# A longer lead for the max pass, earlier shift transposes in the attention pipeline, and the tail's side work moved to match

A Trainium2 kernel in raw Bass, reviewed for correctness before it was run.

## The reference

~~~python
import numpy as np
import jax
import jax.numpy as jnp
def _softmax(x, axis=-1):
    return jax.nn.softmax(x, axis=axis)
def _gelu(x):
    return jax.nn.gelu(x, approximate=True)
def _silu(x):
    return jax.nn.silu(x)
def _sigmoid(x):
    return jax.nn.sigmoid(x)
def _layernorm(x, axis=-1, eps=1e-05):
    m = jnp.mean(x, axis=axis, keepdims=True)
    v = jnp.var(x, axis=axis, keepdims=True)
    return (x - m) / jnp.sqrt(v + eps)
def _scatter_add(tgt, idx, src, axis=0):
    return tgt.at[idx].add(src)
def _segment_sum(src, seg, n):
    return jax.ops.segment_sum(src, seg, n)
kernel_name = 'mk_hybrid_d1_jaxref_r8_5dcdee'
def setup_inputs(seed: int=0):
    np.random.seed(seed)
    _w = jnp.asarray
    def _L0_attn_a_setup():
        import jax, jax.numpy as jnp
        import numpy as np
        DIM = 128
        H = 16
        HD = DIM // H // 2
        LAMBDA_INIT = 0.8 - 0.6 * float(np.exp(-0.3 * 0))
        EPS = 1e-05
        def _rms_norm(x, w, eps):
            return x * jax.lax.rsqrt(jnp.mean(jnp.square(x), axis=-1, keepdims=True) + eps) * w
        key = jax.random.key(seed)
        ks = jax.random.split(key, 9)
        B, N = (4, 512)
        return {'x': jax.random.normal(ks[0], (B, N, DIM), jnp.float32), 'w_qkv': jax.random.normal(ks[1], (3 * DIM, DIM), jnp.float32) * 0.02, 'w_proj': jax.random.normal(ks[2], (DIM, DIM), jnp.float32) * 0.02, 'b_proj': jnp.zeros((DIM,), jnp.float32), 'lambda_q1': jax.random.normal(ks[3], (HD,), jnp.float32) * 0.1, 'lambda_k1': jax.random.normal(ks[4], (HD,), jnp.float32) * 0.1, 'lambda_q2': jax.random.normal(ks[5], (HD,), jnp.float32) * 0.1, 'lambda_k2': jax.random.normal(ks[6], (HD,), jnp.float32) * 0.1, 'sub_norm_w': jnp.ones((2 * HD,), jnp.float32)}
    _L0_attn_a_in = _L0_attn_a_setup()
    def _L0_attn_b_setup():
        import jax, jax.numpy as jnp
        import numpy as np
        HID = 128
        HEADS = 16
        HEAD_DIM = HID // HEADS
        key = jax.random.key(seed)
        ks = jax.random.split(key, 6)
        N, S = (4, 512)
        scale = 1.0 / np.sqrt(HID)
        return {'x': jax.random.normal(ks[0], (N, S, HID), dtype=jnp.float32), 'Wq': jax.random.normal(ks[1], (HID, HID), dtype=jnp.float32) * scale, 'Wk': jax.random.normal(ks[2], (HID, HID), dtype=jnp.float32) * scale, 'Wv': jax.random.normal(ks[3], (HID, HID), dtype=jnp.float32) * scale, 'Wo': jax.random.normal(ks[4], (HID, HID), dtype=jnp.float32) * scale, 'bo': jnp.zeros((HID,), dtype=jnp.float32)}
    _L0_attn_b_in = _L0_attn_b_setup()
    def _L0_ffn_setup():
        import jax, jax.numpy as jnp
        import numpy as np
        TOP_K = 8
        key = jax.random.key(seed)
        ks = jax.random.split(key, 6)
        B, S, D, F, E = (2, 128, 128, 64, 64)
        x = jax.random.normal(ks[0], (B, S, D), dtype=jnp.float32)
        centroids = jax.random.normal(ks[1], (E, D), dtype=jnp.float32) * 0.05
        expert_biases = jnp.zeros((E,), dtype=jnp.float32)
        Ws_up = jax.random.normal(ks[2], (D, F), dtype=jnp.float32) / np.sqrt(D)
        Ws_down = jax.random.normal(ks[3], (F, D), dtype=jnp.float32) / np.sqrt(F)
        W_up = jax.random.normal(ks[4], (E, D, F), dtype=jnp.float32) / np.sqrt(D)
        W_down = jax.random.normal(ks[5], (E, F, D), dtype=jnp.float32) / np.sqrt(F)
        return {'x': x, 'centroids': centroids, 'expert_biases': expert_biases, 'Ws_up': Ws_up, 'Ws_down': Ws_down, 'W_up': W_up, 'W_down': W_down}
    _L0_ffn_in = _L0_ffn_setup()
    _d = {'L0_attn_a_x': _L0_attn_a_in['x'], 'L0_attn_a_w_qkv': _L0_attn_a_in['w_qkv'], 'L0_attn_a_w_proj': _L0_attn_a_in['w_proj'], 'L0_attn_a_b_proj': _L0_attn_a_in['b_proj'], 'L0_attn_a_lambda_q1': _L0_attn_a_in['lambda_q1'], 'L0_attn_a_lambda_k1': _L0_attn_a_in['lambda_k1'], 'L0_attn_a_lambda_q2': _L0_attn_a_in['lambda_q2'], 'L0_attn_a_lambda_k2': _L0_attn_a_in['lambda_k2'], 'L0_attn_a_sub_norm_w': _L0_attn_a_in['sub_norm_w'], 'L0_attn_b_Wq': _L0_attn_b_in['Wq'], 'L0_attn_b_Wk': _L0_attn_b_in['Wk'], 'L0_attn_b_Wv': _L0_attn_b_in['Wv'], 'L0_attn_b_Wo': _L0_attn_b_in['Wo'], 'L0_attn_b_bo': _L0_attn_b_in['bo'], 'L0_ffn_centroids': _L0_ffn_in['centroids'], 'L0_ffn_expert_biases': _L0_ffn_in['expert_biases'], 'L0_ffn_Ws_up': _L0_ffn_in['Ws_up'], 'L0_ffn_Ws_down': _L0_ffn_in['Ws_down'], 'L0_ffn_W_up': _L0_ffn_in['W_up'], 'L0_ffn_W_down': _L0_ffn_in['W_down']}
    _x0 = _d['L0_attn_a_x']
    _d['L0_attn_a_x'] = jax.random.normal(jax.random.fold_in(jax.random.key(seed), 1), (2, 1024, 128), dtype=_x0.dtype)
    del _x0
    return _d
def reference(L0_attn_a_x, L0_attn_a_w_qkv, L0_attn_a_w_proj, L0_attn_a_b_proj, L0_attn_a_lambda_q1, L0_attn_a_lambda_k1, L0_attn_a_lambda_q2, L0_attn_a_lambda_k2, L0_attn_a_sub_norm_w, L0_attn_b_Wq, L0_attn_b_Wk, L0_attn_b_Wv, L0_attn_b_Wo, L0_attn_b_bo, L0_ffn_centroids, L0_ffn_expert_biases, L0_ffn_Ws_up, L0_ffn_Ws_down, L0_ffn_W_up, L0_ffn_W_down):
    def _L0_attn_a_ref(x, w_qkv, w_proj, b_proj, lambda_q1, lambda_k1, lambda_q2, lambda_k2, sub_norm_w):
        import jax, jax.numpy as jnp
        import numpy as np
        DIM = 128
        H = 16
        HD = DIM // H // 2
        LAMBDA_INIT = 0.8 - 0.6 * float(np.exp(-0.3 * 0))
        EPS = 1e-05
        def _rms_norm(x, w, eps):
            return x * jax.lax.rsqrt(jnp.mean(jnp.square(x), axis=-1, keepdims=True) + eps) * w
        B, N, C = x.shape
        scale = HD ** (-0.5)
        qkv = x @ w_qkv.T
        q, k, v = jnp.split(qkv, 3, axis=-1)
        q = q.reshape(B, N, H, 2, HD)
        k = k.reshape(B, N, H, 2, HD)
        v = v.reshape(B, N, H, 2 * HD)
        lam = jnp.exp(jnp.sum(lambda_q1 * lambda_k1)) - jnp.exp(jnp.sum(lambda_q2 * lambda_k2)) + LAMBDA_INIT
        def sdpa(qi, ki):
            s = jnp.einsum('bnhd,bmhd->bhnm', qi, ki) * scale
            p = jax.nn.softmax(s, axis=-1)
            return jnp.einsum('bhnm,bmhe->bhne', p, v)
        a1 = sdpa(q[:, :, :, 0], k[:, :, :, 0])
        a2 = sdpa(q[:, :, :, 1], k[:, :, :, 1])
        o = a1 - lam * a2
        o = _rms_norm(o, sub_norm_w, EPS) * (1.0 - LAMBDA_INIT)
        o = o.transpose(0, 2, 1, 3).reshape(B, N, C)
        return o @ w_proj.T + b_proj
    def _L0_attn_b_ref(x, Wq, Wk, Wv, Wo, bo):
        import jax, jax.numpy as jnp
        import numpy as np
        HID = 128
        HEADS = 16
        HEAD_DIM = HID // HEADS
        N, S, _ = x.shape
        q = (x @ Wq).reshape(N, S, HEADS, HEAD_DIM)
        k = (x @ Wk).reshape(N, S, HEADS, HEAD_DIM)
        v = (x @ Wv).reshape(N, S, HEADS, HEAD_DIM)
        q = jnp.swapaxes(q, 1, 2)
        k = jnp.swapaxes(k, 1, 2)
        v = jnp.swapaxes(v, 1, 2)
        energy = jnp.einsum('nahd,nbhd->nab', q, k)
        attention = jax.nn.softmax(energy / np.sqrt(HEAD_DIM), axis=2)
        out = jnp.einsum('nab,nbsd->nasd', attention, v)
        out = out.reshape(N, S, HID)
        return out @ Wo + bo
    def _L0_ffn_ref(x, centroids, expert_biases, Ws_up, Ws_down, W_up, W_down):
        import jax, jax.numpy as jnp
        import numpy as np
        TOP_K = 8
        B, S, D = x.shape
        E = centroids.shape[0]
        T = B * S
        xf = x.reshape(T, D)
        shared = jax.nn.silu(xf @ Ws_up) @ Ws_down
        aff = xf @ centroids.T
        biased = aff + expert_biases
        _, idx = jax.lax.top_k(biased, TOP_K)
        sel = jnp.take_along_axis(aff, idx, axis=1)
        w = jax.nn.sigmoid(sel)
        w = w / (jnp.sum(w, axis=-1, keepdims=True) + 1e-08)
        cw = jnp.zeros((T, E), dtype=x.dtype).at[jnp.arange(T)[:, None], idx].add(w)
        h = jax.nn.silu(jnp.einsum('td,edf->etf', xf, W_up))
        y = jnp.einsum('etf,efd->etd', h, W_down)
        routed = jnp.einsum('etd,te->td', y, cw)
        return (shared + routed).reshape(B, S, D)
    x = L0_attn_a_x
    x = x + _L0_attn_a_ref(_layernorm(x, axis=-1), L0_attn_a_w_qkv, L0_attn_a_w_proj, L0_attn_a_b_proj, L0_attn_a_lambda_q1, L0_attn_a_lambda_k1, L0_attn_a_lambda_q2, L0_attn_a_lambda_k2, L0_attn_a_sub_norm_w)
    x = x + _L0_ffn_ref(_layernorm(x, axis=-1), L0_ffn_centroids, L0_ffn_expert_biases, L0_ffn_Ws_up, L0_ffn_Ws_down, L0_ffn_W_up, L0_ffn_W_down)
    x = x + _L0_attn_b_ref(_layernorm(x, axis=-1), L0_attn_b_Wq, L0_attn_b_Wk, L0_attn_b_Wv, L0_attn_b_Wo, L0_attn_b_bo)
    x = x + _L0_ffn_ref(_layernorm(x, axis=-1), L0_ffn_centroids, L0_ffn_expert_biases, L0_ffn_Ws_up, L0_ffn_Ws_down, L0_ffn_W_up, L0_ffn_W_down)
    return x
_drawn_inputs = setup_inputs
def setup_inputs(seed=0):
    import zlib
    import numpy as np
    out = dict(_drawn_inputs(seed))
    spreads = {'L0_attn_a_b_proj': (0.0, 0.1),
     'L0_attn_a_sub_norm_w': (1.0, 0.2),
     'L0_attn_b_bo': (0.0, 0.1),
     'L0_ffn_expert_biases': (0.0, 0.1)}
    factors = {'L0_attn_a_lambda_q1': 8.0,
     'L0_attn_a_lambda_k1': 8.0,
     'L0_attn_a_lambda_q2': 8.0,
     'L0_attn_a_lambda_k2': 8.0}
    for name, (base, spread) in spreads.items():
        noise = np.random.default_rng([zlib.crc32(name.encode()), seed]).standard_normal(out[name].shape)
        drawn = base * np.exp(spread * noise) if base else spread * noise
        out[name] = jnp.asarray(drawn.astype(out[name].dtype))
    for name, factor in factors.items():
        out[name] = (out[name] * factor).astype(out[name].dtype)
    return out
~~~

## The kernel before

This version passed the check below.

Parts that the change does not touch are left out, as marked.

~~~python
from contextlib import ExitStack
import numpy as np
import concourse.bass as bass
from concourse import mybir
F32 = mybir.dt.float32
F32R = mybir.dt.float32r
BF16 = mybir.dt.bfloat16
ALU = mybir.AluOpType
ACT = mybir.ActivationFunctionType
AX_X = mybir.AxisListType.X
P = 128
BATCH, SEQ, DIM = 2, 1024, 128
NT = BATCH * SEQ // P
TB = SEQ // P
TOK = BATCH * SEQ
BANK = 512
NCH = TOK // BANK
SHIFTS = 4 * BANK // P
LN_EPS = 1e-5
HEADS_A = 16
HD_A = DIM // HEADS_A // 2
SUBS = 2 * HEADS_A
R = 4
GPB = SUBS // R
NG = BATCH * GPB
VD = 2 * HD_A
SCALE_A = HD_A ** -0.5
LAMBDA_INIT = 0.8 - 0.6 * float(np.exp(-0.3 * 0))
EPS_A = 1e-5
Q_SLOTS = (0, 0, 0, 1, 2, 1)
K_SLOTS = (2, 1, 0, 0, 0, 1)
STRIP = 32
SLOTS = STRIP // HD_A
SHIFT_SLOT = SLOTS - 1
STACK_WRITES = 16 * 2 * 4
FIRST_LOADS = 16 * 2 * len(Q_SLOTS)
MAX_LOADS = 16 * 2 * R
QPG = 2 * TB
NQ = NG * QPG
LEAD = 11
BODY = 2 * QPG
HEAD_Q = 4
PRING = 4
SCORE_ORDER = (1, 3, 0, 2)
def max_tile(a):
    half, j = a // (2 * TB), a // 2 % TB
    return 2 * (j // 4) + a % 2, 4 * half + j % 4
HEADS_B = 16
HD_B = DIM // HEADS_B
SCALE_B = float(1.0 / np.sqrt(HD_B))
S0 = HEADS_B
S1 = SEQ // S0
E, F, TOPK = 64, 64, 8
PAIRS = E // 2
FULL = PAIRS // 2
WIDES = FULL + 1
LAG = 4
FPLACES = 4
HPLACES = LAG + 1
ZSLOTS = 3
GSLOTS = 3
def max_pass_items():
    index = {}
    for g in range(-LEAD, NQ):
        for key in quad_items(g):
            index[key] = len(index)
    return index
def quad_items(g):
    return [("max", g + LEAD, j) for j in range(2)] if 0 <= g + LEAD < NQ else []
def shift_at(g):
    return (g + 2) // TB if (g + 2) % TB == 0 and 0 <= (g + 2) // TB < 2 * NG else None
ITEM = max_pass_items()
def output_at(g):
    return (g - 10) // TB if g >= 10 and (g - 10) % TB == 0 and (g - 10) // TB < 2 * NG else None
def score_tiles():
    tiles = {}
    for g in range(-LEAD, NQ + 4):
        for p in range(R):
            if 0 <= g < NQ:
                tiles["score", g, p] = len(tiles)
            if p == 1 and output_at(g) is not None:
                tiles["out", output_at(g)] = len(tiles)
            if p == 1 and shift_at(g) is not None:
                tiles["shift", shift_at(g)] = len(tiles)
    return tiles
TILE = score_tiles()
TILE_NAME = list(TILE)
def exps(s, p):
    return R * s + p + 1
DVE_OUT = 2 * NG - 2
def ring_order(names):
    return {n: i for i, n in enumerate(names)}
A_ITEM = ring_order(["wT"] + [("xT", c) for c in range(NCH)] + [("va", c) for c in range(NCH)] + ["centT"])
A_LATE = A_ITEM["va", 0]
def a_bank(n):
    return n % 4 if n < A_LATE else 4 + (n - A_LATE) % 3
UP_PIECES = 8
UP_PARTS = 2 * UP_PIECES
def up_piece(s):
    k = (s - 28) // QPG
    return k if s >= 28 and (s - 28) % QPG == 0 and k < UP_PIECES else None
D_ITEM = ring_order([("qk", j, c) for c in range(NCH) for j in range(2)])
SIDE = {
    NQ - 11: [("heads_T", 0)], NQ - 10: [("proj", 0), ("stats", ("f", 0))], NQ - 9: [("norm", ("f", 0))],
    NQ - 7: [("x_T", ("f", 0))], NQ - 6: [("affinity", 0)], NQ - 5: [("top", 0)], NQ - 4: [("sum", 0)], NQ - 2: [("gate_T", 0)],
    (0, 2): [("heads_T", 1)], (0, 4): [("proj", 1), ("stats", ("f", 1))], (0, 6): [("norm", ("f", 1))],
    (0, 8): [("x_T", ("f", 1))], (0, 9): [("affinity", 1)], (0, 11): [("top", 1)], (0, 13): [("sum", 1)],
    (0, 14): [("heads", 1)], (0, 15): [("gate_T", 1)],
    (1, 2): [("heads_T", 2)], (1, 4): [("proj", 2), ("stats", ("f", 2))], (1, 5): [("y_T", 0), ("stats", ("b", 0))],
    (1, 6): [("norm", ("f", 2))], (1, 7): [("norm", ("b", 0))], (1, 8): [("x_T", ("f", 2))], (1, 9): [("affinity", 2)],
    (1, 10): [("heads_T", 3)], (1, 11): [("x_T", ("b", 0)), ("top", 2)], (1, 12): [("proj", 3), ("stats", ("f", 3))],
    (1, 13): [("sum", 2)], (1, 14): [("norm", ("f", 3))], (1, 15): [("gate_T", 2)],
    (2, 1): [("x_T", ("f", 3))], (2, 4): [("affinity", 3)], (2, 6): [("top", 3)], (2, 7): [("sum", 3)], (2, 8): [("gate_T", 3)],
    (4, 1): [("sum", 5)], (4, 3): [("gate_T", 5)],
    (6, 1): [("sum", 7)], (6, 3): [("gate_T", 7)], (6, 7): [("y_T", 5)],
    (7, 5): [("y_T", 6)],
    (8, 0): [("y_T", 7)],
}
def also(where, *items):
    SIDE[where] = SIDE.get(where, []) + list(items)
for n, b in ((2, 0), (4, 1)):
    c, f = 2 * b + 1, 2 * b + NCH
    also((n, 5), ("y_T", n - 1), ("stats", ("b", c)))
    also((n, 7), ("norm", ("b", c)))
    also((n, 9), ("x_T", ("b", c)))
    also((n, 10), ("gram", b))
    also((n, 11), ("gram_k", b))
    also((n, 12), ("q_k", b))
    also((n, 13), ("energy", b))
    also((n, 14), ("soft_exp", b), ("soft_mix", b))
    also((n, 15), ("mix_T", b))
    also((n, 16), ("v_mix", b))
    also((n + 1, 0), ("v_all", 2 * b))
    also((n + 1, 1), ("v_all", 2 * b + 1), ("mix_out", b))
    also((n + 1, 3), ("mix_back", b))
    also((n + 1, 5), ("out_b", 2 * b), ("stats", ("f", f)))
    also((n + 1, 6), ("out_b", 2 * b + 1), ("stats", ("f", f + 1)))
    also((n + 1, 7), ("y_T", n), ("norm", ("f", f)))
    also((n + 1, 8), ("norm", ("f", f + 1)))
    also((n + 1, 9), ("x_T", ("f", f)))
    if b == 0:
        also((n + 1, 9), ("stats", ("b", 2)))
    also((n + 1, 10), ("affinity", f))
    also((n + 1, 11), ("x_T", ("f", f + 1)))
    if b == 0:
        also((n + 1, 11), ("norm", ("b", 2)))
    also((n + 1, 12), ("top", f))
    if b == 0:
        also((n + 1, 13), ("x_T", ("b", 2)))
    also((n + 1, 13), ("sum", f))
    also((n + 1, 14), ("affinity", f + 1))
    also((n + 1, 15), ("gate_T", f))
    also((n + 1, 16), ("top", f + 1))
def full_before(g):
    n, w = divmod(g, WIDES)
# ... lines 156 to 158 left out
DVE_SIDE = ("proj", "stats", "norm", "y_T", "out_b", "top", "sum")
POOL_SIDE = ("stats", "x_T", "affinity", "top", "sum", "heads")
POOL_BUSY = 6
def works(where, stages):
    return any(st[0] in stages for st in SIDE.get(where, ()))
def low_on_pool(g):
    here = divmod(g + 1, WIDES)
    if not POOL_BUSY <= g < 2 * NCH * WIDES - 5:
        return False
    if works(here, POOL_SIDE) or works(here, ("norm",)) or works(divmod(g + 2, WIDES), ("norm",)):
        return False
    return (works(here, DVE_SIDE) or here[1] % 3 == 0)
def lows_before(g, pool):
    return sum(low_on_pool(k) == pool for k in range(g))
SIDE_STEPS = sorted([k for k in SIDE if isinstance(k, int)]) + sorted([k for k in SIDE if not isinstance(k, int)])
BY_DVE = ("proj", "y_T", "out_b", "gram", "gram_k", "q_k", "energy", "mix_T", "v_mix")
BY_ACT = ("heads_T", "x_T", "affinity", "gate_T", "v_all")
SIDE_ITEMS = [(st, not isinstance(k, int)) for k in SIDE_STEPS for st in SIDE[k] if st[0] in BY_DVE + BY_ACT]
SIDE_ITEM = ring_order([st for st, _ in SIDE_ITEMS])
TAIL_SIDE = [st for st, late in SIDE_ITEMS if not late]
TAIL_ITEMS = sum(not late for _, late in SIDE_ITEMS)
FREED_DVE = ring_order([st for st, late in SIDE_ITEMS if st[0] in BY_DVE or not late])
FREED_ACT = ring_order([st for st, late in SIDE_ITEMS if st[0] in BY_ACT and late])
SIDE_ORDER = [st for st, _ in SIDE_ITEMS]
LN = ring_order([("a", c) for c in range(NCH)] + [st[1] for k in SIDE_STEPS for st in SIDE[k] if st[0] == "stats"])
TAIL_BANK, DOWN_BANK, SIDE_BANK = 1, 6, 7
def score_banks():
    wide, bank = TILE["score", NQ - LEAD + 1, 0], []
    for n in range(len(TILE)):
        bank.append(4 + n % 3 if n < wide else 3 if n == wide else bank[n - 4])
    bank[TILE["out", 2 * NG - 1]] = DOWN_BANK
    before = [max((m for m in range(max(0, n - 8), n) if bank[m] == bank[n]), default=None) for n in range(len(TILE))]
    return bank, before
SCORE_BANK, TILE_BEFORE = score_banks()
def side_bank(item):
    return TAIL_BANK if SIDE_ITEM[item] < TAIL_ITEMS else SIDE_BANK
def bank_before(item):
    n = SIDE_ITEM[item]
    return SIDE_ORDER[n - 1] if n else None
def chunk_of(key):
    return key[1] % NCH
def hybrid_layer(nc, x, w_qkv, w_proj, b_proj, lam_q1, lam_k1, lam_q2, lam_k2, sub_w,
                 w_q, w_k, w_v, w_o, b_o, cent, e_bias, ws_up, ws_down, w_up, w_down, out):
    ctx = ExitStack()
    with ctx:
        used = {}
        def sb(name, shape, dt=F32, where=ctx):
            used[where] = used.get(where, 0) + int(np.prod(shape[1:])) * (2 if dt == BF16 else 4)
            return where.enter_context(nc.sbuf_tensor(name, shape, dt))
        def sem(name):
            return ctx.enter_context(nc.semaphore(name))
        X = sb("X", [P, NT, DIM])
        XC = sb("XC", [P, NT, DIM])
        SQ = sb("SQ", [P, NT, DIM])
        XT = sb("XT", [P, TOK])
        raw = ExitStack()
        RAWU = sb("RAWU", [P, E * F], where=raw); RAWD = sb("RAWD", [P, PAIRS * DIM], where=raw)
        RAWSU = sb("RAWSU", [P, P], where=raw); RAWSD = sb("RAWSD", [P, DIM], where=raw)
        raw.close()
        WUL = sb("WUL", [P, E * F], F32R); WDL = sb("WDL", [P, PAIRS * DIM], F32R)
        WSUL = sb("WSUL", [P, P], F32R); WSDL = sb("WSDL", [P, DIM], F32R)
        WUH = sb("WUH", [P, E * F], F32R); WDH = sb("WDH", [P, PAIRS * DIM], F32R)
        WSUH = sb("WSUH", [P, P], F32R); WSDH = sb("WSDH", [P, DIM], F32R)
        ident = sb("ident", [P, P]); identb = sb("identb", [P, P], BF16)
        WT = sb("WT", [P, 4, DIM])
        CT = sb("CT", [P, E]); WVT = sb("WVT", [P, DIM])
        T8 = sb("T8", [P, HD_B]); H16 = sb("H16", [P, HEADS_B])
        BLK = sb("BLK", [P, DIM])
        WB = sb("WB", [P, 4, DIM])
        BPROJ = sb("BPROJ", [P, DIM]); BO = sb("BO", [P, DIM]); EBIAS = sb("EBIAS", [P, E])
        SUBW = sb("SUBW", [P, 2, VD])
        LAM = sb("LAM", [P, 4, HD_A]); lam_p = sb("lam_p", [P, 2, HD_A]); lam_s = sb("lam_s", [P, 2])
# ... lines 231 to 233 left out
        POWER = sb("POWER", [P, 1]); MINUS = sb("MINUS", [P, 1])
        top8 = sb("top8", [P, 4, TOPK]); wsum = sb("wsum", [P, 4]); wrec = sb("wrec", [P, 4])
        lam_e = sb("lam_e", [P, 2]); neg_lam = sb("neg_lam", [P, 1])
        VALL = XC[:].rearrange("p t c -> p (t c)").rearrange("p (g t v) -> p g t v", g=NG, t=TB)
        O = XT[:].rearrange("p (g t v) -> p g t v", g=NG, t=TB)
        kept = used[ctx]
        prep = ExitStack()
        PARTS = sb("PARTS", [P, 3, 2, TOK], BF16, where=prep)
        R1 = SQ[:].rearrange("p t c -> p (t c)").rearrange("p (j n) -> p j n", j=4)
        WQKV = sb("WQKV", [P, 3, DIM], where=prep); WPRJ = sb("WPRJ", [P, DIM], where=prep); CENT = sb("CENT", [E, DIM], where=prep)
        ZEROS = sb("ZEROS", [P, SEQ], BF16, where=prep); ONES = sb("ONES", [P, SEQ], BF16, where=prep)
        prep.close()
        attn = ExitStack()
        PR = sb("PR", [P, PRING, R, BANK], where=attn)
        KB = sb("KB", [P, 2, SEQ], BF16, where=attn)
        QB = sb("QB", [P, 2, SEQ], BF16, where=attn)
        VG = sb("VG", [P, 2, TB, 2, STRIP], where=attn)
        OTS = sb("OTS", [P, 2, BANK], where=attn)
        SHP = sb("SHP", [P, 2, R, 4, SHIFTS // R], BF16, where=attn)
        SHT = sb("SHT", [4 * SHIFTS, 2, P], BF16, where=attn)
        ZERO = sb("ZERO", [P, SHIFTS], where=attn)
        QA = sb("QA", [P, 2, R // 2, SEQ], BF16, where=attn)
        KA = sb("KA", [P, 2, R // 2, BANK], BF16, where=attn)
        NEGMAX = sb("NEGMAX", [P, 2, SHIFTS], where=attn); SHR = sb("SHR", [P, SHIFTS], where=attn)
        OSB = sb("OSB", [P, 2, 4 * R, VD + 1], where=attn)
        ORC = sb("ORC", [P, 4 * R], where=attn); ORT = sb("ORT", [P, 4 * R], where=attn); TM = sb("TM", [P, 4 * R, VD], where=attn)
        attn.close()
        HF = sb("HF", [P, FPLACES, 2, BANK])
        HH = sb("HH", [P, HPLACES, 2, BANK], F32R); HL = sb("HL", [P, HPLACES, 2, BANK], F32R)
        YS = sb("YS", [P, BANK])
        GRAM = sb("GRAM", [P, DIM]); GK = sb("GK", [P, DIM])
        QK = sb("QK", [P, DIM]); QKR = sb("QKR", [P, HEADS_B])
        EN = sb("EN", [P, HEADS_B]); en_m = sb("en_m", [P, 1]); en_s = sb("en_s", [P, 1]); en_r = sb("en_r", [P, 1])
        MIXT = sb("MIXT", [P, DIM]); MIX = sb("MIX", [P, DIM]); VMIX = sb("VMIX", [P, DIM])
        VP = sb("VP", [P, S0, S1]); RT = sb("RT", [P, SEQ])
# ... lines 269 to 271 left out
        XH = sb("XH", [P, TOK], F32R); XL = sb("XL", [P, TOK], F32R)
        CWT = sb("CWT", [E, BANK]); GATE = sb("GATE", [P, GSLOTS, 2, BANK])
        assert used[ctx] <= 207 * 1024, used[ctx]
        CH = SQ[:, TB:TB + 4, 0:E]
        AFF, BI, EX, BR = (SQ[:, j:j + 2, :].rearrange("p t c -> p (t c)").rearrange("p (t e) -> p t e", e=E)
                           for j in (TB + 4, TB + 6, 0, 2))
        PS = ctx.enter_context(nc.psum_tensor("PS", [P, 8, BANK], F32))
        q_stack = nc.dram_tensor("q_stack", (NG, R, HD_A, SLOTS, SEQ), BF16, kind="Internal").ap()
        k_stack = nc.dram_tensor("k_stack", (NG, R, HD_A, SLOTS, SEQ), BF16, kind="Internal").ap()
        gate_d = nc.dram_tensor("gate_d", (2 * NCH, E, BANK), F32, kind="Internal").ap()
        mixed_d = nc.dram_tensor("mixed_d", (BATCH, S0, HD_B, HEADS_B, S1), F32, kind="Internal").ap()
# ... lines 283 to 324 left out
        def _(sp):
# ... lines 326 to 335 left out
            def fill_shift_rows(b):
                for stack, fill in ((q_stack, ZEROS), (k_stack, ONES)):
                    rows = stack[b * GPB:(b + 1) * GPB].rearrange("g r d c n -> (g r d) c n")[:, len(Q_SLOTS):SLOTS, :]
                    sp.dma_start(rows, fill[:].unsqueeze(1).to_broadcast([P, SLOTS - len(Q_SLOTS), SEQ])).then_inc(st_w[b], 16)
            def write_parts(b, part):
                for j, (stack, slots) in enumerate(((q_stack, Q_SLOTS), (k_stack, K_SLOTS))):
# ... lines 342 to 344 left out
                    rows = stack[b * GPB:(b + 1) * GPB].rearrange("g r d c n -> (g r d) c n")[:, places[0]:places[-1] + 1:step, :]
                    sp.dma_start(rows, src.unsqueeze(1).to_broadcast([P, len(places), SEQ])).then_inc(st_w[b], 16)
            def first_rows(part):
                for tile, j, slots in ((QB, 0, Q_SLOTS), (KB, 1, K_SLOTS)):
# ... lines 349 to 421 left out
            def write_gates(n):
                sp.wait_ge(*evacuated(("gate_T", n)))
                sp.dma_start(gate_d[n], CWT[:]).then_inc(gate_w, 16)
            write_gates(0)
# ... lines 426 to 442 left out
        def _(pool):
# ... lines 444 to 492 left out
            def shift_parts(hs):
                pool.wait_ge(m_free, ITEM["max", TB * hs + TB - 1, 1] + 1)
                u = hs % 2
                top, rest = (t.rearrange("p (r t) -> p r t", r=R) for t in (NEGMAX[:, u, :], SHR[:]))
                nc.gpsimd.tensor_tensor(SHP[:, u, :, 0, :], top, ZERO[:].rearrange("p (r t) -> p r t", r=R), op=ALU.add).then_inc(sh_split, 1)
                pool.wait_ge(sh_split, (4 * hs + 1))
                nc.gpsimd.tensor_tensor(rest, top, SHP[:, u, :, 0, :], op=ALU.subtract).then_inc(sh_split, 1)
                pool.wait_ge(sh_split, (4 * hs + 2))
                nc.gpsimd.tensor_tensor(SHP[:, u, :, 1, :], rest, ZERO[:].rearrange("p (r t) -> p r t", r=R), op=ALU.add).then_inc(sh_split, 1)
# ... lines 502 to 513 left out
            nc.gpsimd.tensor_tensor(lam_s[:], lam_p[:, :, 0], lam_p[:, :, 1], op=ALU.add).then_inc(lam_in, 1)
            link(nc.gpsimd.tensor_scalar(SUBW[:], SUBW[:], 1.0 - LAMBDA_INIT, None, ALU.mult))
            shift_parts(0)
            values(0, 0)
# ... lines 518 to 521 left out
            link(nc.gpsimd.tensor_tensor(neg_lam[:], lam_e[:, 1:2], lam_e[:, 0:1], op=ALU.subtract))
            link(nc.gpsimd.tensor_scalar(neg_lam[:], neg_lam[:], -LAMBDA_INIT, None, ALU.add))
            def output(k):
                pool.wait_ge(out_ok, k + 1)
# ... lines 526 to 534 left out
                pool.wait_ge(o_step, base + 4)
                link(nc.gpsimd.tensor_scalar(each[:, :, 1], each[:, :, 1], neg_lam[:], None, ALU.mult))
                nc.gpsimd.tensor_tensor(TM[:], OSB[:, k % 2, :, 0:VD], ORC[:].unsqueeze(2).to_broadcast([P, 4 * R, VD]),
                                        op=ALU.mult).then_inc(o_step, 1)
# ... lines 539 to 556 left out
            def heads(b):
                pool.wait_ge(v_cp, NG)
                nc.gpsimd.tensor_tensor(
                    XC[:, b * TB:(b + 1) * TB, :].rearrange("p t (g v) -> p t g v", v=2 * VD),
                    O[:, b * GPB:(b + 1) * GPB, :, :].rearrange("p g t v -> p t g v"),
                    SUBW[:].rearrange("p j v -> p (j v)").unsqueeze(1).unsqueeze(1).to_broadcast([P, TB, GPB, 2 * VD]),
                    op=ALU.mult).then_inc(heads_ok, 1)
            for hs in range(1, 2 * NG):
                shift_parts(hs)
                if hs >= 2:
                    output(hs - 2)
                if hs % 2 == 0 and hs < 2 * NG - 2:
                    pool.wait_ge(av_done, TB * hs)
                    values((hs // 2 + 1) % 2, hs // 2 + 1)
                if 2 <= hs < 2 * NG - 1:
                    heads_norm(hs - 2)
                if hs == 3:
                    pool.wait_ge(ln_xn, NCH)
                    nc.gpsimd.tensor_tensor(X[:], X[:], BPROJ[:].unsqueeze(1).to_broadcast([P, NT, DIM]), op=ALU.add).then_inc(xb_ok, 1)
                if hs >= 6 and hs % 2 == 0 and hs // 2 - 3 < UP_PIECES:
                    low_up(hs // 2 - 3)
                if hs == 2 * NG - 3:
                    heads(0)
            def side(where):
                for stage, arg in SIDE.get(where, ()):
                    if stage == "heads":
                        heads(arg)
                    elif stage == "x_T" and arg[0] == "f":
                        cols = slice(chunk_of(arg) * BANK, (chunk_of(arg) + 1) * BANK)
                        pool.wait_ge(xh_ok, arg[1] + 1)
                        nc.gpsimd.tensor_tensor(XL[:, cols], XT[:, cols], XH[:, cols].bitcast(F32), op=ALU.subtract).then_inc(xl_ok, 1)
                    elif stage == "stats":
                        root_of(arg)
                    elif stage == "affinity":
                        pool.wait_ge(*evacuated(("affinity", arg)))
                        nc.gpsimd.tensor_tensor(BI, AFF, EBIAS[:].unsqueeze(1).to_broadcast([P, 4, E]), op=ALU.add).then_inc(bi_ok, 1)
                    elif stage == "top":
                        pool.wait_ge(top_ok, arg + 1)
                        pool.wait_ge(ex_ok, arg + 1)
                        nc.gpsimd.tensor_tensor(EX, EX, BR, op=ALU.mult).then_inc(picked, 1)
                    elif stage == "sum":
                        pool.wait_ge(wrec_ok, arg + 1)
                        if arg:
                            pool.wait_ge(*evacuated(("gate_T", arg - 1)))
                        nc.gpsimd.tensor_tensor(CH, EX, wrec[:].unsqueeze(2).to_broadcast([P, 4, E]), op=ALU.mult).then_inc(ch_ok, 1)
                    elif stage == "x_T":
                        tiles = X[:, 4 * arg[1]:4 * arg[1] + 4, :]
                        pool.wait_ge(ln_xn, LN[arg] + 1)
                        nc.gpsimd.tensor_tensor(tiles, tiles, BO[:].unsqueeze(1).to_broadcast([P, 4, DIM]), op=ALU.add).then_inc(x_biased, 1)
            def low(g):
                pool.wait_ge(hh_ok, g + 1)
                if g >= HPLACES:
                    pool.wait_ge(down_ok, g - HPLACES + 1)
                k, f, u = g % HPLACES, g % FPLACES, 2 if is_full(g) else 1
                nc.gpsimd.tensor_tensor(HL[:, k, 0:u, :], HF[:, f, 0:u, :], HH[:, k, 0:u, :].bitcast(F32),
                                        op=ALU.subtract).then_inc(hl_pool, 1)
            for where in range(NQ - BODY + HEAD_Q, NQ):
                side(where)
                if where == NQ - 10:
                    heads_norm(2 * NG - 3)
            for k in (2 * NG - 2, 2 * NG - 1):
                output(k)
                heads_norm(k)
            for g in range(2 * NCH * WIDES):
                n, w = divmod(g, WIDES)
                side((n, w))
                if g and low_on_pool(g - 1):
                    low(g - 1)
            if low_on_pool(2 * NCH * WIDES - 1):
                low(2 * NCH * WIDES - 1)
        @block.scalar
        def _(act):
            def evac(key, dst, src):
                n = A_ITEM[key]
                act.wait_ge(a_full, n + 1)
                nc.scalar.activation(dst, src(a_bank(n)), ACT.Copy).then_inc(a_free, 1)
            def transposed(c):
                evac(("xT", c), XT[:, c * BANK:(c + 1) * BANK], lambda n: PS[:, n, :])
            def values(c):
                b, h = c // 2, c % 2
                evac(("va", c), VALL[:, b * GPB:(b + 1) * GPB, h * 4:(h + 1) * 4, :].rearrange("p g t v -> p t g v"),
                     lambda n: PS[:, n, :].rearrange("p (t g v) -> p t g v", t=4, g=GPB))
            def high_part(j, c):
                n = D_ITEM["qk", j, c]
                act.wait_ge(d_full, n + 1)
                nc.scalar.activation(PARTS[:, 0, j, c * BANK:(c + 1) * BANK], PS[:, 4 + n % 4, :], ACT.Copy).then_inc(qk_hi, 1)
# ... lines 643 to 686 left out
            def exp_quad(s):
                if s >= PRING:
                    act.wait_ge(av_done, s - (PRING - 1))
                for p, r in enumerate(SCORE_ORDER):
# ... lines 691 to 693 left out
                    if p == 0 and s >= 9 and (s - 9) % TB == 0 and (s - 9) // TB < DVE_OUT:
                        evac_out((s - 9) // TB)
                    if p == 1 and output_at(s) is not None and output_at(s) < DVE_OUT:
                        copy_out(output_at(s))
                if up_piece(s) is not None:
                    high_up(up_piece(s))
            def evac_out(k):
# ... lines 701 to 714 left out
            def side(where, routing=False):
                for item in SIDE.get(where, ()):
                    stage, arg = item
                    bank = side_bank(item) if item in SIDE_ITEM else None
                    if routing and (stage != "affinity" or item in TAIL_SIDE):
                        continue
                    if item in TAIL_SIDE:
                        if stage == "affinity":
                            act.wait_ge(*evacuated(item))
                            nc.scalar.activation(EX, AFF, ACT.Exp, scale=-1.0).then_inc(ex_ok, 1)
                    elif stage == "heads_T":
                        side_evac(item, XT[:, arg * BANK:(arg + 1) * BANK], PS[:, bank, :])
                    elif stage == "x_T":
                        cols = slice(chunk_of(arg) * BANK, (chunk_of(arg) + 1) * BANK)
                        act.wait_ge(side_full, SIDE_ITEM[item] + 1)
                        if arg[0] == "b" or arg[1] >= NCH:
                            act.wait_ge(xl_ok, arg[1] % NCH + 1)
                        if arg[0] == "b":
                            nc.scalar.activation(XT[:, cols], PS[:, bank, :], ACT.Copy).then_inc(side_act, 1)
                        else:
                            nc.scalar.activation(XT[:, cols], PS[:, bank, :], ACT.Copy)
                            nc.scalar.activation(XH[:, cols], PS[:, bank, :], ACT.Copy).then_inc(xh_ok, 1)
                            act.wait_ge(xh_ok, arg[1] + 1)
                            act.sem_inc(side_act, 1)
                    elif stage == "affinity":
                        if not routing:
                            side_evac(item, AFF, PS[:, bank, 0:4 * E].rearrange("p (t e) -> p t e", e=E))
                            continue
# ... lines 743 to 807 left out
        def _(dve):
            nsteps = [0]
            def link(ins):
                nsteps[0] += 1
                ins.then_inc(dve_step, 1)
                dve.wait_ge(dve_step, nsteps[0])
            def stats(key):
                n, c = LN[key], chunk_of(key)
                for t in range(4):
# ... lines 817 to 820 left out
                link(last)
                nc.vector.tensor_scalar(ln_ve[:, n % 2, :], ln_mv[:, n % 2, :, 1], LN_EPS, None, ALU.add).then_inc(ln_var, 1)
            def norm(key):
                n, c = LN[key], chunk_of(key)
                dve.wait_ge(ln_r_ok, n + 1)
# ... lines 826 to 920 left out
            def side(where):
                for item in SIDE.get(where, ()):
# ... lines 923 to 938 left out
                    elif stage in ("proj", "out_b"):
# ... lines 940 to 942 left out
                        else:
                            dve.wait_ge(x_biased, arg + 1)
                        nc.vector.tensor_tensor(tiles, tiles, PS[:, bank, :], op=ALU.add).then_inc(side_dve, 1)
                    elif stage == "y_T":
                        tiles = X[:, 4 * (arg % NCH):4 * (arg % NCH) + 4, :].rearrange("p t c -> p (t c)")
                        nc.vector.tensor_tensor(tiles, tiles, PS[:, bank, :], op=ALU.add).then_inc(side_dve, 1)
                    elif stage == "stats":
                        c = chunk_of(arg)
# ... lines 951 to 982 left out
                    elif stage == "energy":
                        link(nc.vector.tensor_reduce(en_m[:], PS[:, bank, 0:HEADS_B], axis=AX_X, op=ALU.max))
                        nc.vector.tensor_scalar(EN[:], PS[:, bank, 0:HEADS_B], en_m[:], None, ALU.subtract).then_inc(side_dve, 1)
                        dve.wait_ge(*evacuated(item))
                        dve.sem_inc(en_in, 1)
# ... lines 988 to 1020 left out
        def _(pe):
            mm = nc.tensor.matmul
            def ring(key, items, full, free, put):
                n = items[key]
                if n >= 4:
                    pe.wait_ge(free, n - 3)
                put(a_bank(n) if items is A_ITEM else 4 + n % 4).then_inc(full, 1)
            def transposes(tiles):
                def put(n):
                    for j, t in enumerate(tiles):
# ... lines 1031 to 1090 left out
            def m_items(which):
                for key in which:
# ... lines 1093 to 1115 left out
                    last.then_inc(m_full, 1)
            def shift_tile(hs):
                n = TILE["shift", hs]
                bank_free(n)
                pe.wait_ge(sh_split, 4 * (hs + 1))
# ... lines 1121 to 1123 left out
            def bank_free(n):
                before = TILE_BEFORE[n]
                if before is not None:
                    kind, *at = TILE_NAME[before]
                    if kind == "score":
                        pe.wait_ge(p_ready, exps(*at))
                    elif kind == "out":
                        pe.wait_ge(out_ok, at[0] + 1)
                    else:
                        pe.wait_ge(sht_ok, at[0] + 1)
                elif SCORE_BANK[n] == 3:
                    pe.wait_ge(m_free, ITEM["max", NQ - 1, 1] + 1)
            def scores(s, p):
                n, q = TILE["score", s, p], s % QPG
# ... lines 1138 to 1156 left out
            def weighted_values(s, h):
                q = s % QPG
                mt, u = q % TB, s // QPG % 2
                if mt == 0 and h == 0:
                    return
                if h == 0 or mt == 0:
                    pe.wait_ge(p_ready, exps(s, R - 1))
                if q == 0:
                    pe.wait_ge(v_cp, s // QPG + 1)
                if mt == 0 and s:
                    pe.wait_ge(o_evac, s // TB)
                cols = slice(h * BANK // 2, (h + 1) * BANK // 2) if mt else slice(0, BANK)
                for r in range(R):
                    last = mm(PS[STRIP * r:STRIP * (r + 1), 7, cols], VG[:, u, mt, r // 2, :], PR[:, s % PRING, r, cols],
                              start=mt == 0, stop=mt == TB - 1 and h == 1)
                if h:
                    last.then_inc(av_done, 1)
            def quad(s):
                items = quad_items(s)
                scored, valued = s >= 0, s >= 1
                if scored:
                    scores(s, 0)
                m_items(items[:1])
                if scored:
                    scores(s, 1)
                if output_at(s) is not None:
                    out_tile(output_at(s))
                if valued:
                    weighted_values(s - 1, 0)
                if shift_at(s) is not None:
                    shift_tile(shift_at(s))
                if scored:
                    scores(s, 2)
                m_items(items[1:2])
                if scored:
                    scores(s, 3)
                if s >= NQ - BODY + HEAD_Q:
                    side(s)
                if valued:
                    weighted_values(s - 1, 1)
            def side(where):
                for item in SIDE.get(where, ()):
                    stage, arg = item
                    bank = side_bank(item) if item in SIDE_ITEM else None
                    if item not in SIDE_ITEM:
                        continue
                    before = bank_before(item)
                    if before is not None:
                        pe.wait_ge(*evacuated(before))
                    elif SIDE_ITEM[item] == 0:
                        pe.wait_ge(m_free, ITEM["max", NQ - 1, 1] + 1)
                    if stage == "heads_T":
                        pe.wait_ge(heads_ok, arg // 2 + 1)
                        last = transposes([XC[:, 4 * arg + j, :] for j in range(4)])(bank)
                    elif stage == "proj":
                        pe.wait_ge(*evacuated(("heads_T", arg)))
                        last = tokens(XT, WT[:, 3, :], arg)(bank)
                    elif stage == "x_T":
                        c = chunk_of(arg)
                        pe.wait_ge(ln_xn, LN[arg] + 1)
                        last = transposes([XC[:, 4 * c + j, :] for j in range(4)])(bank)
                    elif stage == "affinity":
                        pe.wait_ge(*evacuated(("x_T", ("f", arg))))
                        for j in range(4):
                            t = 4 * (arg % NCH) + j
                            last = mm(PS[:, bank, j * E:(j + 1) * E], XT[:, t * P:(t + 1) * P], CT[:], start=True, stop=True)
                    elif stage == "gate_T":
                        pe.wait_ge(ch_ok, arg + 1)
                        for j in range(4):
# ... lines 1226 to 1249 left out
                    elif stage == "v_all":
                        pe.wait_ge(*evacuated(("v_mix", arg // 2)))
                        pe.wait_ge(*evacuated(("x_T", ("b", arg))))
                        last = chunk(VMIX[:], arg)(bank)
                    elif stage == "out_b":
# ... lines 1255 to 1261 left out
            def up(g):
                n, w = divmod(g, WIDES)
                cols = slice(n % NCH * BANK, (n % NCH + 1) * BANK)
                if g >= ZSLOTS:
                    before = g - ZSLOTS
                    if is_full(before):
                        pe.wait_ge(hf_ok, full_before(before) + 1)
                    else:
                        pe.wait_ge(silu_ok, before + 1)
                for u in range(2 if w < FULL else 1):
                    j = 2 * w + u
                    wh, wl = (WUH[:, j * P:(j + 1) * P], WUL[:, j * P:(j + 1) * P]) if w < FULL else (WSUH[:], WSUL[:])
                    last = split3(PS[:, 2 * (g % ZSLOTS) + u, :], wh, wl, XH[:, cols], XL[:, cols], True, True)
                last.then_inc(z_full, 1)
            def down(g):
# ... lines 1277 to 1281 left out
                if low_on_pool(g):
                    pe.wait_ge(hl_pool, lows_before(g + 1, True))
                else:
                    pe.wait_ge(hl_ok, lows_before(g + 1, False))
                for u in range(2 if w < FULL else 1):
                    j = 2 * w + u
                    wh, wl = (WDH[:, j * DIM:(j + 1) * DIM], WDL[:, j * DIM:(j + 1) * DIM]) if w < FULL else (WSDH[:], WSDL[:])
                    last = split3(PS[:, DOWN_BANK, :], wh, wl, HH[:, k, u, :], HL[:, k, u, :], j == 0, w == FULL)
                last.then_inc(down_ok, 1)
            for s in range(-LEAD, NQ):
                if s == -2:
                    pe.wait_ge(a_free, len(A_ITEM))
                quad(s)
            pe.wait_ge(w_lo, 3 + UP_PIECES)
            pe.wait_ge(xl_ok, 1)
            pe.wait_ge(*evacuated(("gate_T", 0)))
            up(0)
            for h in range(2):
                weighted_values(NQ - 1, h)
            up(1)
            out_tile(2 * NG - 1)
            for g in range(2 * NCH * WIDES):
                n, w = divmod(g, WIDES)
                if g == LAG:
                    pe.wait_ge(out_ok, 2 * NG)
                side((n, w))
                if w == 0 and n:
# ... lines 1309 to 1316 left out
_INS = ["L0_attn_a_x", "L0_attn_a_w_qkv", "L0_attn_a_w_proj", "L0_attn_a_b_proj", "L0_attn_a_lambda_q1",
# ... lines 1318 to 1320 left out
_OUTS = [((BATCH, SEQ, DIM), "float32")]
def kernel(**inputs):
# ... lines 1323 to 1328 left out
    for name in _INS:
        a = _np.ascontiguousarray(inputs[name])
        arrays[f"in_{name}_dram"] = a
        args.append(nc.dram_tensor(f"in_{name}_dram", a.shape, _mybir.dt.from_np(a.dtype), kind="ExternalInput").ap())
    for i, (shape, dtype) in enumerate(_OUTS):
        dt = _mybir.dt.from_np(_np.dtype(dtype))
        args.append(nc.dram_tensor(f"out_{i}_dram", shape, dt, kind="ExternalOutput").ap())
# ... lines 1336 to 1339 left out
~~~

## The change

The max pass now runs twelve quads ahead of the scores instead of eleven, and the shift transpose of each half-group is issued at the end of quad 8·hs−3 instead of in the middle of quad 8·hs−2. This gives the shift rows more time to be evacuated and loaded before the scores at quad 8·hs need them, and keeps the transpose from holding back the third and fourth score tiles of its quad. The tile numbering in `score_tiles` follows the new issue order. The first FFN routing work moves one quad earlier, because the max pass's PSUM banks come free one quad earlier.

~~~diff
--- before.py
+++ after.py
@@ -36,9 +36,9 @@
 FIRST_LOADS = 16 * 2 * len(Q_SLOTS)
 MAX_LOADS = 16 * 2 * R
 QPG = 2 * TB
 NQ = NG * QPG
-LEAD = 11
+LEAD = 12
 BODY = 2 * QPG
 HEAD_Q = 4
 PRING = 4
 SCORE_ORDER = (1, 3, 0, 2)
@@ -67,9 +67,9 @@
     return index
 def quad_items(g):
     return [("max", g + LEAD, j) for j in range(2)] if 0 <= g + LEAD < NQ else []
 def shift_at(g):
-    return (g + 2) // TB if (g + 2) % TB == 0 and 0 <= (g + 2) // TB < 2 * NG else None
+    return (g + 3) // TB if (g + 3) % TB == 0 and 0 <= (g + 3) // TB < 2 * NG else None
 ITEM = max_pass_items()
 def output_at(g):
     return (g - 10) // TB if g >= 10 and (g - 10) % TB == 0 and (g - 10) // TB < 2 * NG else None
 def score_tiles():
@@ -79,10 +79,10 @@
             if 0 <= g < NQ:
                 tiles["score", g, p] = len(tiles)
             if p == 1 and output_at(g) is not None:
                 tiles["out", output_at(g)] = len(tiles)
-            if p == 1 and shift_at(g) is not None:
-                tiles["shift", shift_at(g)] = len(tiles)
+        if shift_at(g) is not None:
+            tiles["shift", shift_at(g)] = len(tiles)
     return tiles
 TILE = score_tiles()
 TILE_NAME = list(TILE)
 def exps(s, p):
@@ -100,10 +100,10 @@
     k = (s - 28) // QPG
     return k if s >= 28 and (s - 28) % QPG == 0 and k < UP_PIECES else None
 D_ITEM = ring_order([("qk", j, c) for c in range(NCH) for j in range(2)])
 SIDE = {
-    NQ - 11: [("heads_T", 0)], NQ - 10: [("proj", 0), ("stats", ("f", 0))], NQ - 9: [("norm", ("f", 0))],
-    NQ - 7: [("x_T", ("f", 0))], NQ - 6: [("affinity", 0)], NQ - 5: [("top", 0)], NQ - 4: [("sum", 0)], NQ - 2: [("gate_T", 0)],
+    NQ - 12: [("heads_T", 0)], NQ - 11: [("proj", 0), ("stats", ("f", 0))], NQ - 10: [("norm", ("f", 0))],
+    NQ - 8: [("x_T", ("f", 0))], NQ - 7: [("affinity", 0)], NQ - 6: [("top", 0)], NQ - 5: [("sum", 0)], NQ - 3: [("gate_T", 0)],
     (0, 2): [("heads_T", 1)], (0, 4): [("proj", 1), ("stats", ("f", 1))], (0, 6): [("norm", ("f", 1))],
     (0, 8): [("x_T", ("f", 1))], (0, 9): [("affinity", 1)], (0, 11): [("top", 1)], (0, 13): [("sum", 1)],
     (0, 14): [("heads", 1)], (0, 15): [("gate_T", 1)],
     (1, 2): [("heads_T", 2)], (1, 4): [("proj", 2), ("stats", ("f", 2))], (1, 5): [("y_T", 0), ("stats", ("b", 0))],
@@ -611,9 +611,9 @@
                 nc.gpsimd.tensor_tensor(HL[:, k, 0:u, :], HF[:, f, 0:u, :], HH[:, k, 0:u, :].bitcast(F32),
                                         op=ALU.subtract).then_inc(hl_pool, 1)
             for where in range(NQ - BODY + HEAD_Q, NQ):
                 side(where)
-                if where == NQ - 10:
+                if where == NQ - 11:
                     heads_norm(2 * NG - 3)
             for k in (2 * NG - 2, 2 * NG - 1):
                 output(k)
                 heads_norm(k)
@@ -1182,15 +1182,15 @@
                 if output_at(s) is not None:
                     out_tile(output_at(s))
                 if valued:
                     weighted_values(s - 1, 0)
-                if shift_at(s) is not None:
-                    shift_tile(shift_at(s))
                 if scored:
                     scores(s, 2)
                 m_items(items[1:2])
                 if scored:
                     scores(s, 3)
+                if shift_at(s) is not None:
+                    shift_tile(shift_at(s))
                 if s >= NQ - BODY + HEAD_Q:
                     side(s)
                 if valued:
                     weighted_values(s - 1, 1)
~~~

## The check

The check is the build for the chip, then a run in the instruction-level simulator with its race detector on. The run must end, and the outputs must be finite and agree with the reference within bounds. The ways it can end:

A. it passes
B. a data race: two accesses to the same memory (SBUF, PSUM or DRAM) that nothing orders, a PSUM bank conflict among them
C. a semaphore race: a wait that different increments can meet, or an increment or clear that is not ordered with a wait and can change what the wait sees
D. deadlock or hang: instructions wait on each other for ever, whether the build finds the cycle, the simulator stops, or the run times out
E. NaN or inf turns up in an output or on the way
F. wrong values: finite, but they differ from the reference by more than the check allows
G. a read of memory that was never written or still holds another tile's data, or an access out of bounds
H. the build refuses the kernel: no space, an operand or instruction that the hardware rules do not allow, or a check of the builder such as low-precision accumulation
I. the chip stops the program with an error

## The review, before the run

**Tile order.** `score_tiles` now numbers score 0, score 1, out, score 2, score 3, shift. `quad` issues them in that same order, so `TILE_BEFORE` still describes the real bank history. With `LEAD` 12, shift tile 0 is issued at s = -3 and is tile number 0. Shift tile 31 is issued at 245.

**Steady state, safe.**
- `shift_parts(hs)` waits for max item 8hs+7, issued at quad 8hs-5. Its transpose comes at the end of 8hs-3, and the scores at 8hs.
- The `m_items` of a quad come before its shift tile, and the next user of that bank is three tiles later. No cycle with the max ring appears in the visible code.
- `SHP` and `NEGMAX` have two halves. Max items of half hs+2 start at 8hs+4, after PE waited on `sh_split` for half hs, so reuse is ordered.
- Pool's `values` waits for `av_done` of 8hs, then `shift_parts(hs+1)` runs. Its transpose is at 8hs+5, so there is no cycle.

**Tail, safe.**
- The last max item is issued at 243. `heads_T 0` at 244 waits for `m_free` before using bank 1.
- `wide` becomes score (245, 0) in bank 3, and `bank_free` waits for the last max item there.
- Shift 31 and `proj 0` again share a quad, now 245. `heads(0)` runs on Pool at hs = 29, well before.
- The `evac_out`/out work of half 30 falls at 249 and 250. The moved `affinity` and `top` form no cycle with it.
- Out tile 31 still gets bank 6, with a predecessor inside the eight-tile window.

**Start, the doubtful place.** Tile 0 gets bank `4 + 0 % 3` = 4, and `TILE_BEFORE[0]` is None. `SCORE_BANK[0]` is not 3, so `bank_free(0)` waits for nothing.

Bank 4 does have an earlier user. `A_ITEM` is wT 0, xT 1–4, va 5–8, centT 9, with `A_LATE` = 5. So `a_bank(5)` = 4 and `a_bank(8)` = 4. ACT's `values(3)` evacuates item 8 from bank 4 with `ACT.Copy` and `then_inc(a_free, 1)`.

The guard against that read is `if s == -2: pe.wait_ge(a_free, len(A_ITEM))`, placed before `quad(s)`. Earlier the first shift tile was issued inside quad -2, just after this wait. Now it is issued at the end of quad -3, before the wait. The guard did not move with `shift_at`.

What else could order the two? `shift_tile(0)` waits for `sh_split` ≥ 4. That comes from Pool, which waits for `m_free` from DVE, which follows PE's max matmuls in banks 0–3. None of these visible steps waits for `a_free`. The wait for centT is only `a_free` ≥ 7, which leaves item 8 open. Pool's `values(0, 0)`, which consumes VALL, comes after `shift_parts(0)`.

In practice sixteen max items have passed by then, so ACT has probably finished its copy. Time is not order, however: PE writes bank 4 and ACT reads bank 4 with no semaphore path between them. The Trainium skill's PSUM page says engines must be kept apart per bank and quadrant by semaphores, and that hardware does not arbitrate. A race detector should report this pair.

The remaining doubt is hidden ACT or Pool code that might wait on ACT's later work before the max pass. An explicit wait at exactly the old position suggests no such path exists.

**Others.** Shapes, dtypes and arithmetic are untouched. SBUF allocation does not depend on `LEAD`. Counts of `sh_split`, `m_free` and tile semaphores are unchanged.

Least trust: the unchanged `s == -2` wait against the new shift tile at s = -3.

A 0.17, B 0.70, C 0.02, D 0.06, E 0.01, F 0.02, G 0.01, H 0.005, I 0.005.

Forecast: B

## The result

The version failed with a data race.

~~~text
PsumBankConflict: PSUM bank conflict (core 0): PE WRITE(PS) and the earlier Activation READ(PS) both use PSUM bank 4, partitions 0-31, and nothing orders them: the earlier instruction is Activation instruction #27 and engine PE is only synchronized with Activation instructions through #25. Two engines may not access one 2048-byte PSUM bank within the same 32-partition quadrant at the same time, reads included and whether or not their bytes overlap (here partitions 0-127 on Activation and 0-63 on PE): the bank is one single-ported RAM per partition and the hardware does not arbitrate. On trn2 the NEFF runs to completion and NRT reports TRAINIUM_NC_ERROR_TYPE_PSUM_COLLISION (NRT_EXEC_COMPLETED_WITH_ERR, code 1004), a colliding read can return corrupted data and a colliding Activation or DVE write is mostly dropped; measured for every pairing of a PE write, an Activation read or write and a DVE read or write in one block, clean across quadrants and across banks. Order the two with a semaphore wait, or put them on different banks. (neuron-cc's scheduler fences such pairs, in a pass concourse does not run; Tile serializes the accesses to each PSUM bank.)
Prior Instruction I-2797 : ACT Activation wait:S[a_full]>=9 out=[dt.float32@XC_set+1088:[[2048, 128], [16, 4], [128, 8], [1, 16]]] in=[dt.float32@PS_set+2048:[[4096, 128], [1, 512]], 0, 1, 0] func=ActivationFunctionType.Copy  update:S[a_free]++1
Current Instruction I-9078 :  PE Matmult wait:S[sh_split]>=4 out=[dt.bfloat16@PS_set+4096:[[8192, 64], [1, 128]]] in=[dt.bfloat16@identb_set:[[128, 128], [1, 128]], dt.bfloat16@SHP_set:[[128, 128], [1, 64]]] start_tensor_calc=True stop_tensor_calc=True is_transpose=True tile_size=(128, 64) tile_position=(0, 0)  update:S[s_full]++1
~~~

## The repair

A later version passed the same check. Against the failing version:

~~~diff
--- before.py
+++ after.py
@@ -1283,19 +1283,19 @@
                     pe.wait_ge(hl_pool, lows_before(g + 1, True))
                 else:
                     pe.wait_ge(hl_ok, lows_before(g + 1, False))
                 for u in range(2 if w < FULL else 1):
                     j = 2 * w + u
                     wh, wl = (WDH[:, j * DIM:(j + 1) * DIM], WDL[:, j * DIM:(j + 1) * DIM]) if w < FULL else (WSDH[:], WSDL[:])
                     last = split3(PS[:, DOWN_BANK, :], wh, wl, HH[:, k, u, :], HL[:, k, u, :], j == 0, w == FULL)
                 last.then_inc(down_ok, 1)
             for s in range(-LEAD, NQ):
-                if s == -2:
+                if s == 9 - LEAD:
                     pe.wait_ge(a_free, len(A_ITEM))
                 quad(s)
             pe.wait_ge(w_lo, 3 + UP_PIECES)
             pe.wait_ge(xl_ok, 1)
             pe.wait_ge(*evacuated(("gate_T", 0)))
             up(0)
             for h in range(2):
                 weighted_values(NQ - 1, h)
             up(1)
~~~

## Why

**The fault.** The change moves the first shift transpose in front of the wait that guarded its bank.

`shift_at` becomes `(g + 3) // TB`, so shift tile 0 belongs to quad s = -3, since (-3 + 3) // 8 = 0. In the version before it belonged to s = -2. The PE loop keeps this line:

`if s == -2:` followed by `pe.wait_ge(a_free, len(A_ITEM))`

It stands in front of `quad(s)`. Before the change, PE waited for all ten evacuations and then issued quad -2 with the shift tile in it. After the change, quad -3 issues the shift tile at its end, and the wait follows it.

**The bank.** Shift tile 0 is tile number 0, so `score_banks` gives it `4 + n % 3` = 4. It has no predecessor, so `TILE_BEFORE[0]` is None. Its bank is not 3, so `bank_free(0)` waits for nothing.

Bank 4 is not new, however. `A_ITEM` runs wT 0, xT 1 to 4, va 5 to 8, centT 9, and `A_LATE` is 5. `a_bank(8)` is 4 + (8 - 5) % 3 = 4. Item 8 is `("va", 3)`, which ACT evacuates with `ACT.Copy`.

**The message.** The prior instruction waits for `a_full` >= 9, which is n + 1 for n = 8. It reads `PS_set+2048`, which is 4 × 512 fp32, bank 4. Its output offset in `XC_set`, 1088, is b = 1 (8 × 128) plus h = 1 (4 × 16), so `values(3)`.

The current instruction waits for `sh_split` >= 4, that is `4 * (hs + 1)` with hs = 0. It writes `PS_set+4096` in bf16, byte 8192, again bank 4. The `sh_split` chain comes from Pool, after `m_free`, and carries nothing from this ACT copy. The tool says the same: PE is synchronised with ACT through #25, and the copy is #27.

**The repair.** One line changes: `if s == 9 - LEAD:`. With `LEAD` 12 this is s = -3, and with the old `LEAD` 11 it would have been -2. The wait again stands before the quad that holds shift tile 0. That quad is set by `shift_at`, not by `LEAD`: the two agree here, but `LEAD` 11 with the new `shift_at` would put the wait behind the tile again.

The printed `evac` gives `a_free` one increment per item, so with ten items reaching 10 requires the copy of item 8 to have completed. This is a true order, so it cures the fault.

The wait also covers the later first uses of banks 5 and 6 by tiles 1 and 2. Those come at s = 0, and even in the failing version they stood behind the wait at -2.

The moved `SIDE` entries, `where == NQ - 11`, and the new tile order play no part in this conflict. They are all kept in the repaired version, which passed.

**Not settled.** The message does not show which wait brings PE up to ACT #25. Nor does any run show how close in time the copy and the transpose come, or whether a wrong value would result.

## On a chip

It could do harm if the two accesses overlap in time. The Trainium skill's PSUM page reports that a TensorE write and a ScalarE read on one bank and quadrant raise `PSUM_COLLISION` with status 1004, and that colliding reads mostly return wrong data, here part of the values that `values(3)` copies into `VALL`. Whether they would overlap in this kernel is not shown; the quads from -12 to -3 put twenty max items in front of the transpose in PE's program.

## The review in hindsight

The review was right in letter and cause. The deciding step was to take the None in `TILE_BEFORE[0]` as a question rather than as safety: it asked who used bank 4 before the tile ring existed, and found `a_bank(8)` = 4. It then placed `s == -2` against the new s = -3 and saw that the guard had not moved with `shift_at`.

It also checked other orders: `sh_split` leads back through Pool and `m_free`, with no visible wait for `a_free`, and the wait for centT, `a_free` ≥ 7, does not reach item 8. The tool named the same pair, bank and semaphore wait.

Its closing step was weaker. "An explicit wait at exactly the old position suggests no such path exists" is an inference, because a wait can be redundant. The review said as much by leaving the doubt open, and the run settled it.

## What to carry to other kernels

When a change moves an instruction earlier, list the one-off waits placed by absolute loop index and check which of them it has jumped over. A ring's first use of a PSUM bank has no predecessor inside the ring, so look for the bank's user in the earlier phase and for the wait that orders the two. Derive a guard's position from whatever places the instruction it guards: here that is `shift_at`, and `9 - LEAD` matches it for this `LEAD` and this `shift_at`, so it needs checking again when either changes. Between two engines, many instructions in between do not count as order: look for the semaphore path.
